# A change to a kernel

A Trainium2 kernel in Tile for eight cores. Each change is traced through the code before it is run; then its result is given, and at the end why.

## The inputs

From the reference program:

~~~python
kernel_name = 'mk_sandwich_d1_jaxref_r8_d74506'
~~~

The reference program's inputs, by name, type and shape, before any split over the cores:

~~~text
L0_attn_x: bfloat16 [16, 256, 128]
L0_attn_w_qkv: bfloat16 [384, 128]
L0_attn_b_qkv: bfloat16 [384]
L0_attn_w_o: bfloat16 [128, 128]
L0_attn_b_o: bfloat16 [128]
L0_ffn_Wqkv: bfloat16 [384, 128]
L0_ffn_bqkv: bfloat16 [384]
L0_ffn_Wo: bfloat16 [128, 128]
L0_ffn_bo: bfloat16 [128]
L0_ffn_g1: bfloat16 [128]
L0_ffn_be1: bfloat16 [128]
L0_ffn_g2: bfloat16 [128]
L0_ffn_be2: bfloat16 [128]
L0_ffn_Wg: bfloat16 [8, 128]
L0_ffn_W1: bfloat16 [8, 128, 512]
L0_ffn_b1: bfloat16 [8, 512]
L0_ffn_W2: bfloat16 [8, 512, 128]
L0_ffn_b2: bfloat16 [8, 128]
~~~

## The kernel

This version passes the check below. Parts that the changes do not touch are left out, as marked.

~~~python
from contextlib import ExitStack
import ml_dtypes
import numpy as np
import concourse.bass as bass
import concourse.tile as tile
from concourse import mybir
from concourse.kernels.custom_comms.mesh import tile_mesh_allgather_device, tile_mesh_alltoall_device
F32 = mybir.dt.float32
BF16 = mybir.dt.bfloat16
F16 = mybir.dt.float16
ALU = mybir.AluOpType
AF = mybir.ActivationFunctionType
AX = mybir.AxisListType
EPS = 1e-5
GROUPS = [list(range(8))]
LN_EXP_SET = 6
LEAD = 5
CAP = 64
def input_shard_spec():
    return {"L0_attn_x": (("core_a", "core_b", "hbm"), None, None)}
def _consts():
    p = np.arange(128)
    eye = np.eye(128)
    pos = p % 8
    bf = np.zeros((128, 7, 128), np.float32)
    bf[:, 0] = eye
    bf[:, 1] = eye - 1.0 / 128
    bf[:, 2] = p[:, None] < p[None, :]
    bf[:, 3] = 1.0
    for r in range(8):
        bf[r, 4] = pos == r
        bf[r, 5] = -30000.0 * (pos != r)
    blk = np.zeros((128, 8, 64), np.float32)
    for r in range(8):
        blk[r, r] = 1.0
    for e in range(2):
        bf[e, 6, 64 * e : 64 * e + 64] = 1.0
    base = np.zeros((128, 2, 8), np.float32)
    base[0] = float(CAP) * np.arange(8)
    bf = np.concatenate([bf.reshape(128, -1), blk.reshape(128, -1), base.reshape(128, -1)], 1)
    f32 = np.zeros((128, 128 + 4 + 4 + 16 + 16), np.float32)
    f32[:, 0:128] = eye - 1.0 / 128
# ... lines 43 to 45 left out
    f32[:, 136:152] = np.tile(float(CAP) * np.arange(8), 2)[None, :]
    f32[:, 152:168] = np.tile(8.0 - np.arange(8), 2)[None, :]
    h = np.zeros((128, 512 + 256), np.float16)
    h[:, :512] = np.arange(512)[None, :]
    h[:, 512:640] = eye
    h[:, 640:768] = 1.0
    return bf.astype(ml_dtypes.bfloat16), f32, h
def kernel(tc: tile.TileContext, ins: dict, outs: list) -> None:
    nc = tc.nc
# ... lines 55 to 57 left out
    cb_d = nc.inline_tensor(cb_np, name="cb")
    cf_d = nc.inline_tensor(cf_np, name="cf")
    ch_d = nc.inline_tensor(ch_np, name="ch")
    V, A, G, T = nc.vector, nc.scalar, nc.gpsimd, nc.tensor
    with (
        tc.tile_pool(name="const", bufs=1) as cp,
        tc.tile_pool(name="work", bufs=1) as wk,
        tc.tile_pool(name="rot", bufs=3) as rot,
        tc.tile_pool(name="psa", bufs=2, space=bass.MemoryType.PSUM) as psa,
        tc.tile_pool(name="psp", bufs=1, space=bass.MemoryType.PSUM) as psp,
        ExitStack() as st1,
    ):
# ... lines 70 to 75 left out
        psb = st1.enter_context(tc.tile_pool(name="psb", bufs=2, space=bass.MemoryType.PSUM))
        def acc(dt=F32, n=512):
            return psa.tile([128, n], dt, name="acc", tag="acc")
        def bank(which, dt=F32, n=512):
            return psp.tile([128, n], dt, name=which, tag=which)
        def wt(shape, dt, name):
            return wk.tile(shape, dt, name=name)
        x0 = wt([128, 4, 128], BF16, "x0")
        nc.sync.dma_start(out=x0[:].rearrange("p b d -> p (b d)"), in_=x[:, :, :].rearrange("s (n b) d -> (s n) (b d)", b=4))
        cb = cp.tile([128, cb_np.shape[1]], BF16, name="cb")
        nc.scalar.dma_start(out=cb[:, 0:256], in_=cb_d[:, 0:256])
        ident, cen, tri, ones_b, mskl, mskr = (cb[:, 128 * k : 128 * k + 128] for k in range(6))
        blk = cb[:, 896 : 896 + 512]
        base16 = cb[:, 1408:1424]
        blkT = cb[:, 768:896]
        wq1 = cp.tile([128, 3, 128], BF16, name="wq1")
        nc.scalar.dma_start(out=wq1[:], in_=ins["L0_attn_w_qkv"][:, :].rearrange("(t p) d -> p t d", p=128))
        brow = cp.tile([12, 128], BF16, name="brow")
        nc.sync.dma_start(out=brow[0:3, :], in_=ins["L0_attn_b_qkv"][:].rearrange("(t p) -> t p", p=128))
        cf = cp.tile([128, cf_np.shape[1]], F32, name="cf")
        G.dma_start(out=cf[:, 128:], in_=cf_d[:, 128:])
        wo1 = cp.tile([128, 128], BF16, name="wo1")
        nc.scalar.dma_start(out=wo1[:], in_=ins["L0_attn_w_o"][:, :])
        nc.sync.dma_start(out=brow[3:6, :], in_=ins["L0_ffn_bqkv"][:].rearrange("(t p) -> t p", p=128))
        wq2 = cp.tile([128, 3, 128], BF16, name="wq2")
        G.dma_start(out=wq2[:], in_=ins["L0_ffn_Wqkv"][:, :].rearrange("(t p) d -> p t d", p=128))
        wo2 = cp.tile([128, 128], BF16, name="wo2")
        G.dma_start(out=wo2[:], in_=ins["L0_ffn_Wo"][:, :])
        wg = cp.tile([8, 128], BF16, name="wg")
        G.dma_start(out=wg[:], in_=ins["L0_ffn_Wg"][:, :])
        G.dma_start(out=cf[:, 0:128], in_=cf_d[:, 0:128])
# ... lines 107 to 109 left out
        gb = cp.tile([128, 4, 128], BF16, name="gb")
        for k, nm in enumerate(("L0_ffn_g1", "L0_ffn_be1", "L0_ffn_g2", "L0_ffn_be2")):
            nc.sync.dma_start(out=gb[:, k, :], in_=ins[nm][:].partition_broadcast(128))
        ch = cp.tile([128, ch_np.shape[1]], F16, name="ch")
        nc.sync.dma_start(out=ch[:], in_=ch_d[:, :])
        iota, ident16, ones16 = ch[:, 0:512], ch[:, 512:640], ch[:, 640:768]
        b1p = cp.tile([128, 4, 128], BF16, name="b1p")
        G.memset(b1p[:], 0.0)
        nc.sync.dma_start(out=b1p[0:8, :, :], in_=ins["L0_ffn_b1"][:, :].rearrange("(k e) (c f) -> (e c) k f", e=2, c=4))
        b2p = cp.tile([128, 4, 128], BF16, name="b2p")
        G.memset(b2p[:], 0.0)
        nc.sync.dma_start(out=b2p[0:2, :, :], in_=ins["L0_ffn_b2"][:, :].rearrange("(k e) d -> e k d", e=2))
        w1 = cp.tile([128, 8, 512], BF16, name="w1")
        nc.sync.dma_start(out=w1[:], in_=ins["L0_ffn_W1"][:, :, :].rearrange("e d f -> d e f"))
        w2 = cp.tile([128, 32, 128], BF16, name="w2")
        nc.sync.dma_start(out=w2[:], in_=ins["L0_ffn_W2"][:, :, :].rearrange("e (c p) d -> p (e c) d", p=128))
        epsc = cp.tile([128, 1], F32, name="epsc")
        V.memset(epsc[:], EPS)
        def moments(src, n, name):
            st = wt([128, n, 6], F32, name + "_st")
            mv = wt([128, n, 2], F32, name + "_mv")
            for b in range(n):
                V.bn_stats(out=st[:, b, :], in_=src[:, b, :])
            for b in range(n):
                V.bn_aggr(out=mv[:, b, :], in_=st[:, b, :])
            return mv
        def rstd(mv, n, name, between=None):
            ln = wt([128, n], F32, name + "_ln")
            rs = wt([128, n], F32, name + "_rs")
            A.activation(out=ln[:], in_=mv[:, :, 1], func=AF.Ln, bias=epsc[:])
            if between:
                between()
            A.activation(out=rs[:], in_=ln[:], func=AF.Exp, scale=-0.5)
            return rs
        def stats(src, n, name):
            mv = moments(src, n, name)
            return mv, rstd(mv, n, name)
        def norm(eng, dst, src, mv, rs, b):
            eng.tensor_scalar(
                out=dst, in0=src, scalar1=mv[:, b, 0:1], scalar2=rs[:, b : b + 1], op0=ALU.subtract, op1=ALU.mult
            )
        turn = iter(range(100))
        def crit(dt=F32, n=512):
            return bank("po%d" % (next(turn) % 2), dt, n)
        a32 = wt([128, 4, 128], F32, "a32")
        a16 = wt([128, 4, 128], BF16, "a16")
        alo = wt([128, 2, 128], BF16, "alo")
        def cpt(shape, dt, name):
            return cp.tile(shape, dt, name=name)
# ... lines 159 to 221 left out
        kT = wt([128, 512], BF16, "kT")
        qb = wt([128, 512], BF16, "qb")
        q4 = wt([128, 4, 512], BF16, "q4")
        vA = wt([128, 4, 16, 9], BF16, "vA")
# ... lines 226 to 228 left out
        wq1T = cp.tile([128, 3, 128], BF16, name="wq1T")
        bc1 = cp.tile([128, 3], F32, name="bc1")
        pieces = prep()
        pqk = {}
        def masked_q(cs):
            for k in range(4):
                V.tensor_scalar(out=q4[:, k, cs], in0=qb[:, cs], scalar1=cf[:, 128 + k : 129 + k], scalar2=None, op0=ALU.mult)
        def qk(s, pq, pk):
            cs = slice(256 * s, 256 * s + 256)
            T.matmul(pq[:, 0:256], lhsT=wq1T[:, 0, :], rhs=aT[:, cs], start=True, stop=True)
            T.matmul(pk[:, 0:256], lhsT=wq1T[:, 1, :], rhs=aT[:, cs], start=True, stop=True)
            A.activation(out=kT[:, cs], in_=pk[:, 0:256], func=AF.Identity, bias=bc1[:, 1:2])
            V.tensor_scalar(out=qb[:, cs], in0=pq[:, 0:256], scalar1=bc1[:, 0:1], scalar2=None, op0=ALU.add)
        def values(s):
            pv = acc()
            for m in range(2):
                t = 2 * s + m
                T.matmul(pv[:, 128 * m : 128 * m + 128], lhsT=aT[:, 128 * t : 128 * t + 128], rhs=wq1T[:, 2, :], start=True, stop=True)
            V.tensor_copy(out=vA[:, 2 * s : 2 * s + 2, :, 0:8], in_=pv[:, 0:256].rearrange("p (t h c) -> p t h c", t=2, h=16))
        def setup():
# ... lines 249 to 266 left out
            big = [psb.tile([128, 1024], F32, name="pqk", tag="big") for _ in range(2)]
            qk(0, big[0], big[1])
            masked_q(slice(0, 128))
            qk(1, crit(), crit())
            values(0)
            scores(0)
            scores(1)
            next(pieces)
            masked_q(slice(256, 384))
            values(1)
            return mv, rs
        SC1 = float(1.0 / np.sqrt(np.float32(128)))
        SC2 = float(1.0 / np.sqrt(32.0))
        sct = {}
        steps = [(s, ip, m) for s in range(2) for ip in range(2) for m in range(2)]
        def scores(n):
            g, (s, ip, m) = n // 8, steps[n % 8]
            sc = sct[n] = psb.tile([128, 1024], F32, name="sc", tag="big")
            for i2 in range(2):
                i = 2 * ip + i2
                T.matmul(
                    sc[:, 512 * i2 : 512 * i2 + 512].rearrange("p (j l) -> p j l", j=4),
                    lhsT=kT[32 * i : 32 * i + 32, 256 * s + 128 * m : 256 * s + 128 * m + 128],
                    rhs=q4[32 * i : 32 * i + 32, :, 256 * s + 128 * g : 256 * s + 128 * g + 128],
                    start=True, stop=True, tile_position=(32 * i, 0),
                )
        hTs, pos = {}, {}
        def heads(g, s):
            po = pos.pop((g, s))
            pov = po[:, 0:144].rearrange("p (h c) -> p h c", h=16)
            rc = wt([128, 16], F32, "rc%d%d" % (g, s))
            V.reciprocal(out=rc[:], in_=pov[:, :, 8])
            hd = wt([128, 16, 8], BF16, "hd%d%d" % (g, s))
            V.tensor_tensor(out=hd[:], in0=pov[:, :, 0:8], in1=rc[:].unsqueeze(2).to_broadcast([128, 16, 8]), op=ALU.mult)
            return hd
        def turn_heads(g, s, hd):
            pt = acc(BF16, 1024)
            T.transpose(pt[:, 0:128], hd[:].rearrange("p h c -> p (h c)"), ident)
            V.tensor_copy(
                out=hTs[g][:].rearrange("p (b s n) -> p s b n", b=2, s=2)[:, s],
                in_=pt[:, 0:128].rearrange("p (b n) -> p b n", b=2),
            )
        def step(n):
            g, (s, ip, m) = n // 8, steps[n % 8]
            if n % 8 == 0:
                hTs[g] = wt([128, 256], BF16, "hT%d" % g)
            if (ip, m) == (0, 0):
                pos[g, s] = bank("po%d" % s)
            e = rot.tile([128, 8, 128], BF16, name="ex", tag="ex")
            A.activation(out=e[:].rearrange("p j l -> p (j l)"), in_=sct.pop(n)[:], func=AF.Exp, scale=SC1)
            if n + 2 < 16:
                scores(n + 2)
            pov = pos[g, s][:, 0:144].rearrange("p (h c) -> p h c", h=16)
            for ij in range(8):
                h = 8 * ip + ij
                T.matmul(
                    pov[:, h, :], lhsT=e[:, ij, :], rhs=vA[:, 2 * s + m, h, :],
                    start=(ip == 0 and m == 0 and ij == 0), stop=(m == 1), skip_group_check=True,
                )
        prs, x1ss, lns = {}, {}, {}
        def residual(part):
            if part == 0:
                prs[1] = bank("po0")
            kw = dict(start=part == 0, stop=False, skip_group_check=True)
            prv = prs[1][:, 0:256].rearrange("p (b d) -> p b d", b=2)
            if part == 0:
                T.matmul(prv, lhsT=ident, rhs=a16[:, 2:4, :], **kw)
            elif part == 1:
                T.matmul(prv, lhsT=ident, rhs=alo[:], **kw)
            else:
                T.matmul(prv, lhsT=ones_b, rhs=bo1p[:].unsqueeze(1).to_broadcast([128, 2, 128]), **kw)
        def project(g):
            if g == 0:
                prs[0] = acc()
            prv = prs[g][:, 0:256].rearrange("p (b d) -> p b d", b=2)
            for b in range(2):
                T.matmul(
                    prv[:, b, :], lhsT=hTs[g][:, 128 * b : 128 * b + 128], rhs=wo1T[:],
                    start=(g == 0), stop=True, skip_group_check=True,
                )
            if g == 0:
                r1 = wt([128, 2, 128], F32, "r1")
                V.tensor_tensor(out=r1[:], in0=prv, in1=a32[:, 0:2, :], op=ALU.add)
                prv = r1
            prs[g] = prv
            lns[g] = moments(prv, 2, "ln1%d" % g)
        def finish1(g, rs):
            x1s = x1ss[g] = wt([128, 2, 128], F32, "x1s%d" % g)
            for b in range(2):
                V.scalar_tensor_tensor(
                    out=x1s[:, b, :], in0=prs[g][:, b, :], scalar=rs[:, b : b + 1], in1=x0[:, 2 * g + b, :], op0=ALU.mult, op1=ALU.add
                )
        def exchange(g, x1s):
            x1 = wt([128, 2, 128], F32, "x1%d" % g)
            tile_mesh_alltoall_device(
                tc, x1[:].rearrange("p b d -> p (b d)"), x1s[:].rearrange("p b d -> p (b d)"),
                pattern="R (s a S) f -> S (R s a) f", sizes={"S": 8, "R": 8, "s": 2, "a": 8}, replica_groups=GROUPS,
            )
            return x1
        g1b, be1b, g2b, be2b = (gb[:, k, :] for k in range(4))
        q2s, v2s = [], []
        for g in range(2):
            q2 = wt([128, 4, 256], BF16, "q2%d" % g)
            G.memset(q2[:], 0.0)
            v2 = wt([128, 2, 4, 33], BF16, "v2%d" % g)
            G.memset(v2[:, :, :, 32:33], 1.0)
            q2s.append(q2)
            v2s.append(v2)
        def gather(g, fin):
            al = wt([128, 8, 256], BF16, "al%d" % g)
            tile_mesh_allgather_device(tc, al[:], fin[:].rearrange("p b d -> p (b d)"), "R p f -> S p R f", replica_groups=GROUPS)
            ov = out[:, :, :].rearrange("s (a R g b) d -> g (s a) R (b d)", R=8, a=8, g=2)[g]
            for k in range(2):
                (nc.sync, nc.gpsimd if g == 0 else nc.scalar)[k].dma_start(out=ov[:, 4 * k : 4 * k + 4], in_=al[:, 4 * k : 4 * k + 4, :])
        def layer2(g, x1s_all):
            N = lambda nm: "%s%d" % (nm, g)
            def bk(tag, dt=F32, n=512):
                if g == 1:
                    return psc[0].tile([128, n], dt, name="cc", tag="cc")
                return acc(dt, n) if tag == "acc" else bank(tag, dt, n)
            ev = V.tensor_copy if g == 0 else A.copy
            x1 = x1s_all[g]
            mv = moments(x1, 2, N("ln2"))
            yield
            rs = rstd(mv, 2, N("ln2"))
            yield
            c16 = wt([128, 2, 128], BF16, N("c16"))
            c32 = wt([128, 2, 128], F32, N("c32"))
            clo = wt([128, 2, 128], BF16, N("clo"))
            for b in range(2):
                norm(V, c16[:, b, :], x1[:, b, :], mv, rs, b)
            for b in range(2):
                norm(G, c32[:, b, :], x1[:, b, :], mv, rs, b)
                G.tensor_tensor(out=clo[:, b, :], in0=c32[:, b, :], in1=c16[:, b, :], op=ALU.subtract)
            pt = bk("acc", BF16, 1024)
            for b in range(2):
                T.transpose(pt[:, 128 * b : 128 * b + 128], c16[:, b, :], ident)
            yield
            cT = wt([128, 256], BF16, N("cT"))
            ev(out=cT[:], in_=pt[:, 0:256])
            yield
            pq = bk("acc")
            T.matmul(pq[:, 0:256], lhsT=wq2T[:, 0, :], rhs=cT[:], start=True, stop=True)
            pk = bk("acc")
            T.matmul(pk[:, 0:256], lhsT=wq2T[:, 1, :], rhs=cT[:], start=True, stop=True)
            yield
            q2, v2 = q2s[g], v2s[g]
            k2 = wt([128, 256], BF16, N("k2"))
            if g == 1:
                A.activation(out=k2[:], in_=pk[:, 0:256], func=AF.Identity, bias=bc[:, 4:5])
            else:
                V.tensor_scalar(out=k2[:], in0=pk[:, 0:256], scalar1=bc[:, 4:5], scalar2=None, op0=ALU.add)
            for h in range(4):
                ps = slice(32 * h, 32 * h + 32)
                if h == 3:
                    A.activation(out=q2[ps, h, :], in_=pq[ps, 0:256], func=AF.Identity, bias=bc[ps, 3:4])
                else:
                    V.tensor_scalar(out=q2[ps, h, :], in0=pq[ps, 0:256], scalar1=bc[ps, 3:4], scalar2=None, op0=ALU.add)
            yield
            pv = bk("acc")
            for b in range(2):
                T.matmul(pv[:, 128 * b : 128 * b + 128], lhsT=cT[:, 128 * b : 128 * b + 128], rhs=wq2T[:, 2, :], start=True, stop=True)
            ev(out=v2[:, :, :, 0:32], in_=pv[:, 0:256].rearrange("p (t h c) -> p t h c", t=2, h=4))
            yield
            po = bk("po1")
            pov = po[:, 0:264].rearrange("p (b h c) -> p b h c", b=2, h=4)
            h2 = wt([128, 2, 128], BF16, N("h2"))
            scs = []
            for b in range(2):
                sc = bk("acc")
                scs.append(sc)
                scv = sc[:].rearrange("p (h q) -> p h q", h=4)
                T.matmul(scv, lhsT=mskl, rhs=mskr.unsqueeze(1).to_broadcast([128, 4, 128]), start=True, stop=False)
                T.matmul(scv, lhsT=k2[:, 128 * b : 128 * b + 128], rhs=q2[:, :, 128 * b : 128 * b + 128], start=False, stop=True)
            yield
            for b in range(2):
                e = rot.tile([128, 4, 128], BF16, name="e2", tag="e2")
                A.activation(out=e[:].rearrange("p h q -> p (h q)"), in_=scs[b][:], func=AF.Exp, scale=SC2)
                for h in range(4):
                    T.matmul(
                        pov[:, b, h, :], lhsT=e[:, h, :], rhs=v2[:, b, h, :],
                        start=(b == 0 and h == 0), stop=True, skip_group_check=True,
                    )
            yield
            rc = wt([128, 2, 4], F32, N("rc2"))
            V.reciprocal(out=rc[:], in_=pov[:, :, :, 32])
            V.tensor_tensor(
                out=h2[:].rearrange("p b (h c) -> p b h c", h=4), in0=pov[:, :, :, 0:32],
                in1=rc[:].unsqueeze(3).to_broadcast([128, 2, 4, 32]), op=ALU.mult,
            )
            pt = bk("acc", BF16, 1024)
            for b in range(2):
                T.transpose(pt[:, 128 * b : 128 * b + 128], clo[:, b, :], ident)
            cTl = wt([128, 256], BF16, N("cTl"))
            ev(out=cTl[:], in_=pt[:, 0:256])
            yield
            pr = bk("po0")
            prv = pr[:, 0:256].rearrange("p (b d) -> p b d", b=2)
            for b in range(2):
                T.matmul(prv[:, b, :], lhsT=ident, rhs=c16[:, b, :], start=(b == 0), stop=False, skip_group_check=True)
                T.matmul(prv[:, b, :], lhsT=ident, rhs=clo[:, b, :], start=False, stop=False, skip_group_check=True)
                T.matmul(prv[:, b, :], lhsT=ones_b, rhs=bo2p[:], start=False, stop=False, skip_group_check=True)
            h2T = wt([128, 2, 128], BF16, N("h2T"))
            pt = bk("acc", BF16, 1024)
            for b in range(2):
                T.transpose(pt[:, 128 * b : 128 * b + 128], h2[:, b, :], ident)
            ev(out=h2T[:].rearrange("p b d -> p (b d)"), in_=pt[:, 0:256])
            yield
            for b in range(2):
                T.matmul(prv[:, b, :], lhsT=h2T[:, b, :], rhs=wo2T[:], start=False, stop=True, skip_group_check=True)
            pg = bk("po1")
            pgv = pg[:, 0:16].rearrange("p (b e) -> p b e", b=2)
            for b in range(2):
                bs = slice(128 * b, 128 * b + 128)
                kw = dict(skip_group_check=True)
                T.matmul(pgv[:, b, :], lhsT=cT[:, bs], rhs=gch[:], start=(b == 0), stop=False, **kw)
                T.matmul(pgv[:, b, :], lhsT=cT[:, bs], rhs=gcl[:], start=False, stop=False, **kw)
                T.matmul(pgv[:, b, :], lhsT=cTl[:, bs], rhs=gch[:], start=False, stop=False, **kw)
# ... lines 485 to 493 left out
            for b in range(2):
                V.scalar_tensor_tensor(out=u[:, b, :], in0=prv[:, b, :], scalar=mv[:, b, 0:1], in1=g1b, op0=ALU.subtract, op1=ALU.mult)
            yield
            lg = wt([128, 2, 8], F32, N("lg"))
            mx = wt([128, 2], F32, N("mx"))
            mi = wt([128, 2], F32, N("mi"))
            oh = wt([128, 2, 8], BF16, N("oh"))
            sl = wt([128, 2, 8], F32, N("sl"))
            slot = wt([128, 2], F32, N("slot"))
            rank8 = cf[:, 152:168].rearrange("p (b e) -> p b e", b=2)
            bc8 = lambda t: t[:].unsqueeze(2).to_broadcast([128, 2, 8])
            for b in range(2):
                V.scalar_tensor_tensor(out=lg[:, b, :], in0=pgv[:, b, :], scalar=rs[:, b : b + 1], in1=lc[:], op0=ALU.mult, op1=ALU.add)
            V.tensor_reduce(out=mx[:], in_=lg[:], axis=AX.X, op=ALU.max)
            for b in range(2):
                V.scalar_tensor_tensor(out=lg[:, b, :], in0=lg[:, b, :], scalar=mx[:, b : b + 1], in1=rank8[:, b, :], op0=ALU.is_ge, op1=ALU.mult)
            yield
            V.tensor_reduce(out=mi[:], in_=lg[:], axis=AX.X, op=ALU.max)
            V.tensor_tensor(out=oh[:], in0=rank8, in1=bc8(mi), op=ALU.is_equal)
            for b in range(2):
                V.scalar_tensor_tensor(out=y16[:, b, :], in0=u[:, b, :], scalar=rs[:, b : b + 1], in1=be1b, op0=ALU.mult, op1=ALU.add)
            yield
            pp = bk("po1")
            ppv = pp[:, 0:16].rearrange("p (b e) -> p b e", b=2)
            T.matmul(pp[:, 0:16], lhsT=ones_b, rhs=base16, start=True, stop=False, skip_group_check=True)
            T.matmul(pp[:, 0:16], lhsT=tri, rhs=oh[:].rearrange("p b e -> p (b e)"), start=False, stop=False, skip_group_check=True)
            T.matmul(ppv[:, 1, :], lhsT=ones_b, rhs=oh[:, 0, :], start=False, stop=True, skip_group_check=True)
            yield
            V.tensor_tensor(out=sl[:], in0=ppv, in1=oh[:], op=ALU.mult)
            V.tensor_reduce(out=slot[:], in_=sl[:], axis=AX.X, op=ALU.add)
            D = wt([128, 2, 512], BF16, N("D"))
            dg = wt([128, 2, 128], F16, N("dg"))
            for b in range(2):
                V.tensor_scalar(out=D[:, b, :], in0=iota, scalar1=slot[:, b : b + 1], scalar2=None, op0=ALU.is_equal)
            for b in range(2):
                G.tensor_scalar(out=dg[:, b, :], in0=ident16, scalar1=slot[:, b : b + 1], scalar2=None, op0=ALU.mult)
            yield
            pd = bk("acc")
            for b in range(2):
                T.matmul(pd[:], lhsT=y16[:, b, :], rhs=D[:, b, :], start=(b == 0), stop=(b == 1))
            yield
            xd = wt([128, 512], BF16, N("xd"))
            A.copy(out=xd[:, 0:256], in_=pd[:, 0:256])
            V.tensor_copy(out=xd[:, 256:512], in_=pd[:, 256:512])
            ps = bk("po1")
            T.matmul(ps[:, 0:256], lhsT=ones16, rhs=dg[:].rearrange("p b t -> p (b t)"), start=True, stop=True)
            yield
            slb = wt([128, 256], F16, N("slb"))
            A.copy(out=slb[:], in_=ps[:, 0:256])
            DT = wt([128, 4, 256], BF16, N("DT"))
            for k in range(4):
                V.tensor_scalar(out=DT[:, k, :], in0=slb[:], scalar1=cf[:, 132 + k : 133 + k], scalar2=None, op0=ALU.is_equal)
            osb = wt([128, 4, 128], BF16, N("osb"))
            pm = bk("po0")
            pmv = pm[:, 0:256].rearrange("p (b d) -> p b d", b=2)
            for b in range(2):
                T.matmul(pmv[:, b, :], lhsT=ident, rhs=y16[:, b, :], start=(b == 0), stop=False, skip_group_check=True)
            hes = {}
            def up(k):
                ph = bk("acc")
                T.matmul(ph[:], lhsT=b1p[:, k, :], rhs=blk, start=True, stop=False, skip_group_check=True)
                for e2 in range(2):
                    e = 2 * k + e2
                    for c in range(4):
                        o = 256 * e2 + 64 * c
                        T.matmul(
                            ph[:, o : o + 64], lhsT=w1[:, e, 128 * c : 128 * c + 128], rhs=xd[:, 64 * e : 64 * e + 64],
                            start=False, stop=(e2 == 1 and c == 3), skip_group_check=True,
                        )
                he = hes[k] = rot.tile([128, 2, 4, 64], BF16, name="he", tag="he")
                hev = he[:].rearrange("p e c t -> p (e c t)")
                A.activation(out=hev, in_=ph[:], func=AF.Relu)
            def down(k):
                po = bk("po1")
                T.matmul(po[:, 0:128], lhsT=blkT, rhs=b2p[:, k, :], start=True, stop=False, skip_group_check=True)
                for c in range(4):
                    for e2 in range(2):
                        T.matmul(
                            po[64 * e2 : 64 * e2 + 64, 0:128], lhsT=hes[k][:, e2, c, :], rhs=w2[:, 4 * (2 * k + e2) + c, :],
                            start=False, stop=(c == 3), tile_position=(0, 64 * e2), skip_group_check=True,
                        )
                (V.tensor_copy if k % 2 else A.copy)(out=osb[:, k, :], in_=po[:, 0:128])
            def combine(k):
                for b in range(2):
                    T.matmul(
                        pmv[:, b, :], lhsT=DT[:, k, 128 * b : 128 * b + 128], rhs=osb[:, k, :],
                        start=False, stop=(k == 3), skip_group_check=True,
                    )
            yield
            up(0)
            up(1)
            yield
            for k in range(4):
                down(k)
                if k + 2 < 4:
                    up(k + 2)
                yield
                if k:
                    combine(k - 1)
            combine(3)
            yield
            z = wt([128, 2, 128], F32, N("z"))
            mv = moments(pmv, 2, N("ln4"))
            yield
            rs = rstd(mv, 2, N("ln4"))
            z4 = wt([128, 2, 128], F32, N("z4"))
            for b in range(2):
                V.scalar_tensor_tensor(out=z[:, b, :], in0=pmv[:, b, :], scalar=mv[:, b, 0:1], in1=g2b, op0=ALU.subtract, op1=ALU.mult)
            yield
            for b in range(2):
                V.scalar_tensor_tensor(out=z4[:, b, :], in0=z[:, b, :], scalar=rs[:, b : b + 1], in1=be2b, op0=ALU.mult, op1=ALU.add)
            mv = moments(z4, 2, N("ln5"))
            yield
            rs = rstd(mv, 2, N("ln5"))
            for b in range(2):
                V.tensor_scalar(out=z4[:, b, :], in0=z4[:, b, :], scalar1=mv[:, b, 0:1], scalar2=None, op0=ALU.subtract)
            yield
            fin = wt([128, 2, 128], BF16, N("fin"))
            for b in range(2):
                V.scalar_tensor_tensor(out=fin[:, b, :], in0=z4[:, b, :], scalar=rs[:, b : b + 1], in1=x1[:, b, :], op0=ALU.mult, op1=ALU.add)
            gather(g, fin)
        x1 = [None, None]
        psc = []
        gens = [layer2(0, x1), layer2(1, x1)]
        ET = mybir.EngineType
        with tc.manual_schedule(engines={ET.PE, ET.Activation, ET.DVE}):
            mv, rs = setup()
            hd = {}
            posts = {
                4: lambda: turn_heads(0, 0, hd[0]),
                8: lambda: turn_heads(0, 1, hd[1]),
                9: lambda: project(0),
                12: lambda: turn_heads(1, 0, hd[2]),
            }
            for n in range(16):
# ... lines 629 to 632 left out
                if n % 4 == 3:
                    hd[n // 4] = heads(n // 8, n // 4 % 2)
                if n < 2:
                    masked_q(slice(256 * n + 128, 256 * n + 256))
                if n < 3:
                    next(pieces, None)
                if n == 0:
                    for b in range(4):
# ... lines 641 to 649 left out
                elif n == 14:
                    residual(0)
                    residual(1)
                    next(pieces, None)
                elif n == 15:
                    residual(2)
                    next(pieces, None)
            next(gens[0])
            turn_heads(1, 1, hd[3])
            next(gens[0])
            project(1)
            next(gens[0])
            rs1 = rstd(lns[1], 2, "ln11")
            next(gens[0])
            finish1(1, rs1)
            x1[1] = exchange(1, x1ss[1])
            for _ in pieces:
                pass
            st1.close()
            psc.append(st1.enter_context(tc.tile_pool(name="psc", bufs=4, space=bass.MemoryType.PSUM)))
            for _ in range(LEAD - 4):
                next(gens[0], None)
            while gens:
                for t in list(gens):
                    try:
                        next(t)
                    except StopIteration:
                        gens.remove(t)
~~~

## The check

Each version is built for the chip and then run in the instruction-level simulator with its race detector on. The run must end, and the outputs must be finite and agree with the reference within bounds. A version can fail by a data race, a semaphore race, a deadlock, NaN or inf, wrong values, a read of memory that it has not written, or a refusal by the build. The simulator fills memory that was never written with NaN and refuses most reads of bytes that still belong to an earlier tile. Tile gives a tile its slot at its first write; tiles of one tag take their slots in the order in which the code first writes them, while other ready work may be reordered; a deadlock over slots is found when the kernel is built.

## Change 1, to the kernel above

~~~diff
--- before.py
+++ after.py
@@ -15,6 +15,7 @@
 GROUPS = [list(range(8))]
 LN_EXP_SET = 6
 LEAD = 5
+BIG = 1e30
 CAP = 64
 def input_shard_spec():
     return {"L0_attn_x": (("core_a", "core_b", "hbm"), None, None)}
@@ -29,7 +30,7 @@
     bf[:, 3] = 1.0
     for r in range(8):
         bf[r, 4] = pos == r
-        bf[r, 5] = -30000.0 * (pos != r)
+        bf[r, 5] = -1e30 * (pos != r)
     blk = np.zeros((128, 8, 64), np.float32)
     for r in range(8):
         blk[r, r] = 1.0
@@ -291,13 +292,14 @@
                     start=True, stop=True, tile_position=(32 * i, 0),
                 )
         hTs, pos = {}, {}
+        rc1, rc2, cm = wt([128, 64], F32, "rc1"), wt([128, 16], F32, "rc2"), wt([128, 2], F32, "cm")
         def heads(g, s):
             po = pos.pop((g, s))
             pov = po[:, 0:144].rearrange("p (h c) -> p h c", h=16)
-            rc = wt([128, 16], F32, "rc%d%d" % (g, s))
-            V.reciprocal(out=rc[:], in_=pov[:, :, 8])
+            rc = rc1[:, 32 * g + 16 * s : 32 * g + 16 * s + 16]
+            V.reciprocal(out=rc, in_=pov[:, :, 8])
             hd = wt([128, 16, 8], BF16, "hd%d%d" % (g, s))
-            V.tensor_tensor(out=hd[:], in0=pov[:, :, 0:8], in1=rc[:].unsqueeze(2).to_broadcast([128, 16, 8]), op=ALU.mult)
+            V.tensor_tensor(out=hd[:], in0=pov[:, :, 0:8], in1=rc.unsqueeze(2).to_broadcast([128, 16, 8]), op=ALU.mult)
             return hd
         def turn_heads(g, s, hd):
             pt = acc(BF16, 1024)
@@ -372,13 +374,56 @@
             G.memset(v2[:, :, :, 32:33], 1.0)
             q2s.append(q2)
             v2s.append(v2)
+        als = {}
         def gather(g, fin):
-            al = wt([128, 8, 256], BF16, "al%d" % g)
-            tile_mesh_allgather_device(tc, al[:], fin[:].rearrange("p b d -> p (b d)"), "R p f -> S p R f", replica_groups=GROUPS)
+            n = 256 + 4 * g
+            al = als[g] = wt([128, 8, n], BF16, "al%d" % g)
+            tile_mesh_allgather_device(tc, al[:], fin[:], "R p f -> S p R f", replica_groups=GROUPS)
             ov = out[:, :, :].rearrange("s (a R g b) d -> g (s a) R (b d)", R=8, a=8, g=2)[g]
             for k in range(2):
-                (nc.sync, nc.gpsimd if g == 0 else nc.scalar)[k].dma_start(out=ov[:, 4 * k : 4 * k + 4], in_=al[:, 4 * k : 4 * k + 4, :])
-        def layer2(g, x1s_all):
+                (nc.sync, nc.gpsimd if g == 0 else nc.scalar)[k].dma_start(out=ov[:, 4 * k : 4 * k + 4], in_=al[:, 4 * k : 4 * k + 4, 0:256])
+        ft = wt([128, 8], F32, "ft")
+        def verdict(dst):
+            for k, (t, op) in enumerate(((rc1, ALU.max), (rc1, ALU.min), (rc2, ALU.max), (rc2, ALU.min))):
+                V.tensor_reduce(out=ft[:, k : k + 1], in_=t[:], axis=AX.X, op=op)
+            tot = ft[:, 4:5]
+            V.tensor_scalar(out=tot, in0=cm[:, 0:1], scalar1=CAP + 0.5, scalar2=None, op0=ALU.is_le)
+            for src, lim, op in (
+                (cm[:, 1:2], CAP + 0.5, ALU.is_le), (ft[:, 0:1], BIG, ALU.is_le), (ft[:, 2:3], BIG, ALU.is_le),
+                (ft[:, 1:2], 1.0 / BIG, ALU.is_ge), (ft[:, 3:4], 1.0 / BIG, ALU.is_ge),
+            ):
+                V.scalar_tensor_tensor(out=tot, in0=src, scalar=float(lim), in1=tot, op0=op, op1=ALU.add)
+            V.tensor_scalar(out=dst, in0=tot, scalar1=5.5, scalar2=None, op0=ALU.is_lt)
+        def softmax_rows(sc, scale):
+            n = sc.shape[1] // 128
+            mx = rot.tile([128, 1], F32, name="smx", tag="smx")
+            V.tensor_reduce(out=mx[:], in_=sc, axis=AX.X, op=ALU.max)
+            V.tensor_scalar(out=mx[:], in0=mx[:], scalar1=-scale, scalar2=None, op0=ALU.mult)
+            e = rot.tile([128, 256], BF16, name="sme", tag="sme")
+            A.activation(out=e[:, 0 : 128 * n], in_=sc, func=AF.Exp, scale=scale, bias=mx[:])
+            pt = acc(BF16, 1024)
+            for k in range(n):
+                T.transpose(pt[:, 128 * k : 128 * k + 128], e[:, 128 * k : 128 * k + 128], ident)
+            eT = rot.tile([128, 2, 128], BF16, name="smT", tag="smT")
+            V.tensor_copy(out=eT[:, 0:n, :], in_=pt[:, 0 : 128 * n].rearrange("p (n q) -> p n q", n=n))
+            return eT
+        def safe_attention1(g, s):
+            po = pos[g, s] = bank("po%d" % s)
+            pov = po[:, 0:144].rearrange("p (h c) -> p h c", h=16)
+            for h in range(16):
+                r = slice(32 * (h // 4), 32 * (h // 4) + 32)
+                sc = psc[0].tile([128, 512], F32, name="cc", tag="cc")
+                T.matmul(
+                    sc[:, 0:256], lhsT=q4[r, h % 4, 256 * s + 128 * g : 256 * s + 128 * g + 128], rhs=kT[r, 256 * s : 256 * s + 256],
+                    start=True, stop=True, tile_position=(32 * (h // 4), 0),
+                )
+                eT = softmax_rows(sc[:, 0:256], SC1)
+                for m in range(2):
+                    T.matmul(
+                        pov[:, h, :], lhsT=eT[:, m, :], rhs=vA[:, 2 * s + m, h, :],
+                        start=(h == 0 and m == 0), stop=(m == 1), skip_group_check=True,
+                    )
+        def layer2(g, x1s_all, safe=False):
             N = lambda nm: "%s%d" % (nm, g)
             def bk(tag, dt=F32, n=512):
                 if g == 1:
@@ -431,15 +476,27 @@
             po = bk("po1")
             pov = po[:, 0:264].rearrange("p (b h c) -> p b h c", b=2, h=4)
             h2 = wt([128, 2, 128], BF16, N("h2"))
+            if safe:
+                for b in range(2):
+                    bs = slice(128 * b, 128 * b + 128)
+                    for h in range(4):
+                        sc = bk("acc")
+                        T.matmul(sc[:, 0:128], lhsT=mskr, rhs=mskl, start=True, stop=False)
+                        T.matmul(sc[:, 0:128], lhsT=q2[:, h, bs], rhs=k2[:, bs], start=False, stop=True)
+                        eT = softmax_rows(sc[:, 0:128], SC2)
+                        T.matmul(
+                            pov[:, b, h, :], lhsT=eT[:, 0, :], rhs=v2[:, b, h, :],
+                            start=(b == 0 and h == 0), stop=True, skip_group_check=True,
+                        )
             scs = []
-            for b in range(2):
+            for b in range(0 if safe else 2):
                 sc = bk("acc")
                 scs.append(sc)
                 scv = sc[:].rearrange("p (h q) -> p h q", h=4)
                 T.matmul(scv, lhsT=mskl, rhs=mskr.unsqueeze(1).to_broadcast([128, 4, 128]), start=True, stop=False)
                 T.matmul(scv, lhsT=k2[:, 128 * b : 128 * b + 128], rhs=q2[:, :, 128 * b : 128 * b + 128], start=False, stop=True)
             yield
-            for b in range(2):
+            for b in range(0 if safe else 2):
                 e = rot.tile([128, 4, 128], BF16, name="e2", tag="e2")
                 A.activation(out=e[:].rearrange("p h q -> p (h q)"), in_=scs[b][:], func=AF.Exp, scale=SC2)
                 for h in range(4):
@@ -448,11 +505,11 @@
                         start=(b == 0 and h == 0), stop=True, skip_group_check=True,
                     )
             yield
-            rc = wt([128, 2, 4], F32, N("rc2"))
-            V.reciprocal(out=rc[:], in_=pov[:, :, :, 32])
+            rc = rc2[:, 8 * g : 8 * g + 8].rearrange("p (b h) -> p b h", b=2)
+            V.reciprocal(out=rc, in_=pov[:, :, :, 32])
             V.tensor_tensor(
                 out=h2[:].rearrange("p b (h c) -> p b h c", h=4), in0=pov[:, :, :, 0:32],
-                in1=rc[:].unsqueeze(3).to_broadcast([128, 2, 4, 32]), op=ALU.mult,
+                in1=rc.unsqueeze(3).to_broadcast([128, 2, 4, 32]), op=ALU.mult,
             )
             pt = bk("acc", BF16, 1024)
             for b in range(2):
@@ -518,81 +575,102 @@
             T.matmul(pp[:, 0:16], lhsT=ones_b, rhs=base16, start=True, stop=False, skip_group_check=True)
             T.matmul(pp[:, 0:16], lhsT=tri, rhs=oh[:].rearrange("p b e -> p (b e)"), start=False, stop=False, skip_group_check=True)
             T.matmul(ppv[:, 1, :], lhsT=ones_b, rhs=oh[:, 0, :], start=False, stop=True, skip_group_check=True)
+            for b in range(2):
+                T.matmul(pp[:, 16:24], lhsT=ones_b, rhs=oh[:, b, :], start=False, stop=(b == 1), skip_group_check=True)
+            if safe:
+                T.matmul(pp[:, 32:48], lhsT=tri, rhs=oh[:].rearrange("p b e -> p (b e)"), start=False, stop=False, skip_group_check=True)
+                T.matmul(pp[:, 40:48], lhsT=ones_b, rhs=oh[:, 0, :], start=False, stop=True, skip_group_check=True)
+                place = wt([128, 2], F32, N("place"))
+                V.tensor_tensor(out=sl[:], in0=pp[:, 32:48].rearrange("p (b e) -> p b e", b=2), in1=oh[:], op=ALU.mult)
+                V.tensor_reduce(out=place[:], in_=sl[:], axis=AX.X, op=ALU.add)
             yield
             V.tensor_tensor(out=sl[:], in0=ppv, in1=oh[:], op=ALU.mult)
             V.tensor_reduce(out=slot[:], in_=sl[:], axis=AX.X, op=ALU.add)
-            D = wt([128, 2, 512], BF16, N("D"))
-            dg = wt([128, 2, 128], F16, N("dg"))
-            for b in range(2):
-                V.tensor_scalar(out=D[:, b, :], in0=iota, scalar1=slot[:, b : b + 1], scalar2=None, op0=ALU.is_equal)
-            for b in range(2):
-                G.tensor_scalar(out=dg[:, b, :], in0=ident16, scalar1=slot[:, b : b + 1], scalar2=None, op0=ALU.mult)
-            yield
-            pd = bk("acc")
-            for b in range(2):
-                T.matmul(pd[:], lhsT=y16[:, b, :], rhs=D[:, b, :], start=(b == 0), stop=(b == 1))
-            yield
-            xd = wt([128, 512], BF16, N("xd"))
-            A.copy(out=xd[:, 0:256], in_=pd[:, 0:256])
-            V.tensor_copy(out=xd[:, 256:512], in_=pd[:, 256:512])
-            ps = bk("po1")
-            T.matmul(ps[:, 0:256], lhsT=ones16, rhs=dg[:].rearrange("p b t -> p (b t)"), start=True, stop=True)
-            yield
-            slb = wt([128, 256], F16, N("slb"))
-            A.copy(out=slb[:], in_=ps[:, 0:256])
-            DT = wt([128, 4, 256], BF16, N("DT"))
-            for k in range(4):
-                V.tensor_scalar(out=DT[:, k, :], in0=slb[:], scalar1=cf[:, 132 + k : 133 + k], scalar2=None, op0=ALU.is_equal)
-            osb = wt([128, 4, 128], BF16, N("osb"))
-            pm = bk("po0")
-            pmv = pm[:, 0:256].rearrange("p (b d) -> p b d", b=2)
-            for b in range(2):
-                T.matmul(pmv[:, b, :], lhsT=ident, rhs=y16[:, b, :], start=(b == 0), stop=False, skip_group_check=True)
-            hes = {}
-            def up(k):
-                ph = bk("acc")
-                T.matmul(ph[:], lhsT=b1p[:, k, :], rhs=blk, start=True, stop=False, skip_group_check=True)
-                for e2 in range(2):
-                    e = 2 * k + e2
+            if not safe:
+                V.tensor_reduce(out=cm[:, g : g + 1], in_=pp[:, 16:24], axis=AX.X, op=ALU.max)
+            for rnd in range(4 if safe else 1):
+                sr = slot
+                if safe:
+                    sr, ok = wt([128, 2], F32, N("sr")), wt([128, 2], F32, N("ok"))
+                    V.tensor_scalar(out=ok[:], in0=place[:], scalar1=float(CAP * rnd), scalar2=None, op0=ALU.is_ge)
+                    V.tensor_scalar(out=sr[:], in0=place[:], scalar1=float(CAP * rnd + CAP), scalar2=None, op0=ALU.is_lt)
+                    V.tensor_tensor(out=ok[:], in0=ok[:], in1=sr[:], op=ALU.mult)
+                    V.tensor_scalar(out=sr[:], in0=slot[:], scalar1=float(-CAP * rnd - 600), scalar2=None, op0=ALU.add)
+                    V.tensor_tensor(out=sr[:], in0=sr[:], in1=ok[:], op=ALU.mult)
+                    V.tensor_scalar(out=sr[:], in0=sr[:], scalar1=600.0, scalar2=None, op0=ALU.add)
+                D = wt([128, 2, 512], BF16, N("D"))
+                dg = wt([128, 2, 128], F16, N("dg"))
+                for b in range(2):
+                    V.tensor_scalar(out=D[:, b, :], in0=iota, scalar1=sr[:, b : b + 1], scalar2=None, op0=ALU.is_equal)
+                for b in range(2):
+                    G.tensor_scalar(out=dg[:, b, :], in0=ident16, scalar1=sr[:, b : b + 1], scalar2=None, op0=ALU.mult)
+                yield
+                pd = bk("acc")
+                for b in range(2):
+                    T.matmul(pd[:], lhsT=y16[:, b, :], rhs=D[:, b, :], start=(b == 0), stop=(b == 1))
+                yield
+                xd = wt([128, 512], BF16, N("xd"))
+                A.copy(out=xd[:, 0:256], in_=pd[:, 0:256])
+                V.tensor_copy(out=xd[:, 256:512], in_=pd[:, 256:512])
+                ps = bk("po1")
+                T.matmul(ps[:, 0:256], lhsT=ones16, rhs=dg[:].rearrange("p b t -> p (b t)"), start=True, stop=True)
+                yield
+                slb = wt([128, 256], F16, N("slb"))
+                A.copy(out=slb[:], in_=ps[:, 0:256])
+                DT = wt([128, 4, 256], BF16, N("DT"))
+                for k in range(4):
+                    V.tensor_scalar(out=DT[:, k, :], in0=slb[:], scalar1=cf[:, 132 + k : 133 + k], scalar2=None, op0=ALU.is_equal)
+                osb = wt([128, 4, 128], BF16, N("osb"))
+                if rnd == 0:
+                    pm = bk("po0")
+                    pmv = pm[:, 0:256].rearrange("p (b d) -> p b d", b=2)
+                    for b in range(2):
+                        T.matmul(pmv[:, b, :], lhsT=ident, rhs=y16[:, b, :], start=(b == 0), stop=False, skip_group_check=True)
+                hes = {}
+                def up(k):
+                    ph = bk("acc")
+                    T.matmul(ph[:], lhsT=b1p[:, k, :], rhs=blk, start=True, stop=False, skip_group_check=True)
+                    for e2 in range(2):
+                        e = 2 * k + e2
+                        for c in range(4):
+                            o = 256 * e2 + 64 * c
+                            T.matmul(
+                                ph[:, o : o + 64], lhsT=w1[:, e, 128 * c : 128 * c + 128], rhs=xd[:, 64 * e : 64 * e + 64],
+                                start=False, stop=(e2 == 1 and c == 3), skip_group_check=True,
+                            )
+                    he = hes[k] = rot.tile([128, 2, 4, 64], BF16, name="he", tag="he")
+                    hev = he[:].rearrange("p e c t -> p (e c t)")
+                    A.activation(out=hev, in_=ph[:], func=AF.Relu)
+                def down(k):
+                    po = bk("po1")
+                    T.matmul(po[:, 0:128], lhsT=blkT, rhs=b2p[:, k, :], start=True, stop=False, skip_group_check=True)
                     for c in range(4):
-                        o = 256 * e2 + 64 * c
+                        for e2 in range(2):
+                            T.matmul(
+                                po[64 * e2 : 64 * e2 + 64, 0:128], lhsT=hes[k][:, e2, c, :], rhs=w2[:, 4 * (2 * k + e2) + c, :],
+                                start=False, stop=(c == 3), tile_position=(0, 64 * e2), skip_group_check=True,
+                            )
+                    (V.tensor_copy if k % 2 else A.copy)(out=osb[:, k, :], in_=po[:, 0:128])
+                def combine(k):
+                    for b in range(2):
                         T.matmul(
-                            ph[:, o : o + 64], lhsT=w1[:, e, 128 * c : 128 * c + 128], rhs=xd[:, 64 * e : 64 * e + 64],
-                            start=False, stop=(e2 == 1 and c == 3), skip_group_check=True,
+                            pmv[:, b, :], lhsT=DT[:, k, 128 * b : 128 * b + 128], rhs=osb[:, k, :],
+                            start=False, stop=(k == 3), skip_group_check=True,
                         )
-                he = hes[k] = rot.tile([128, 2, 4, 64], BF16, name="he", tag="he")
-                hev = he[:].rearrange("p e c t -> p (e c t)")
-                A.activation(out=hev, in_=ph[:], func=AF.Relu)
-            def down(k):
-                po = bk("po1")
-                T.matmul(po[:, 0:128], lhsT=blkT, rhs=b2p[:, k, :], start=True, stop=False, skip_group_check=True)
-                for c in range(4):
-                    for e2 in range(2):
-                        T.matmul(
-                            po[64 * e2 : 64 * e2 + 64, 0:128], lhsT=hes[k][:, e2, c, :], rhs=w2[:, 4 * (2 * k + e2) + c, :],
-                            start=False, stop=(c == 3), tile_position=(0, 64 * e2), skip_group_check=True,
-                        )
-                (V.tensor_copy if k % 2 else A.copy)(out=osb[:, k, :], in_=po[:, 0:128])
-            def combine(k):
-                for b in range(2):
-                    T.matmul(
-                        pmv[:, b, :], lhsT=DT[:, k, 128 * b : 128 * b + 128], rhs=osb[:, k, :],
-                        start=False, stop=(k == 3), skip_group_check=True,
-                    )
-            yield
-            up(0)
-            up(1)
-            yield
-            for k in range(4):
-                down(k)
-                if k + 2 < 4:
-                    up(k + 2)
                 yield
-                if k:
-                    combine(k - 1)
-            combine(3)
-            yield
-            z = wt([128, 2, 128], F32, N("z"))
+                up(0)
+                up(1)
+                yield
+                for k in range(4):
+                    down(k)
+                    if k + 2 < 4:
+                        up(k + 2)
+                    yield
+                    if k:
+                        combine(k - 1)
+                combine(3)
+                yield
+                z = wt([128, 2, 128], F32, N("z"))
             mv = moments(pmv, 2, N("ln4"))
             yield
             rs = rstd(mv, 2, N("ln4"))
@@ -608,9 +686,13 @@
             for b in range(2):
                 V.tensor_scalar(out=z4[:, b, :], in0=z4[:, b, :], scalar1=mv[:, b, 0:1], scalar2=None, op0=ALU.subtract)
             yield
-            fin = wt([128, 2, 128], BF16, N("fin"))
-            for b in range(2):
-                V.scalar_tensor_tensor(out=fin[:, b, :], in0=z4[:, b, :], scalar=rs[:, b : b + 1], in1=x1[:, b, :], op0=ALU.mult, op1=ALU.add)
+            fin = wt([128, 256 + 4 * g], BF16, N("fin"))
+            if g == 1:
+                verdict(fin[:, 256:257])
+            for b in range(2):
+                V.scalar_tensor_tensor(
+                    out=fin[:, 128 * b : 128 * b + 128], in0=z4[:, b, :], scalar=rs[:, b : b + 1], in1=x1[:, b, :], op0=ALU.mult, op1=ALU.add
+                )
             gather(g, fin)
         x1 = [None, None]
         psc = []
@@ -675,3 +757,24 @@
                         next(t)
                     except StopIteration:
                         gens.remove(t)
+        fl, fi = wt([128, 1], BF16, "fl"), wt([1, 1], mybir.dt.int32, "fi")
+        V.tensor_reduce(out=fl[:], in_=als[1][:, :, 256], axis=AX.X, op=ALU.max)
+        pf = acc()
+        T.matmul(pf[0:1, 0:1], lhsT=fl[:], rhs=ones_b[:, 0:1], start=True, stop=True)
+        V.tensor_copy(out=fi[:], in_=pf[0:1, 0:1])
+        bad = nc.values_load(fi[0:1, 0:1], min_val=0, max_val=128)
+        with tc.If(bad > 0):
+            for g in range(2):
+                hTs[g] = wt([128, 256], BF16, "hT%d" % g)
+                for s in range(2):
+                    safe_attention1(g, s)
+                    turn_heads(g, s, heads(g, s))
+                if g == 1:
+                    for part in range(3):
+                        residual(part)
+                project(g)
+                finish1(g, rstd(lns[g], 2, "ln1%d" % g))
+                x1[g] = exchange(g, x1ss[g])
+            for g in range(2):
+                for _ in layer2(g, x1, safe=True):
+                    pass
~~~

### Trace

1. The hunks, in order.
 - Constants: `BIG = 1e30`; mask rows `bf[r, 5]` go from -30000 to -1e30.
 - `heads`: separate `rc%d%d` tiles become slices of `rc1` [128,64]; new `rc2` [128,16] and `cm` [128,2].
 - `gather`: `al` gets width 256 + 4g, `fin[:]` is now two-dimensional, and the output DMAs take `0:256`.
 - New `verdict`, `softmax_rows` (tags `smx`, `sme`, `smT`, plus `acc`) and `safe_attention1` (`cc`, `po0`, `po1`).
 - `layer2`: argument `safe`, count matmuls into `pp[:, 16:24]`, `pp[:, 32:48]` when safe, and the expert part inside `for rnd`.
 - `fin`: [128, 256 + 4g], with a flag in column 256 for g = 1.
 - Tail: reduce the flags, matmul, `values_load`, and `tc.If(bad > 0)` around a repeat.

2. Mask. `T.matmul(scv, lhsT=mskl, rhs=mskr...)` sums over r the product (pos k == r) · (-1e30 · (pos q != r)). Equal positions give 0, and others give one -1e30 among zeros. The value is finite in bf16 and in fp32. Adding a score leaves it -1e30, and `AF.Exp` with `scale=SC2` sees about -1.8e29, which gives 0. No inf arises.

3. `rc1`. Does every column have a writer before `verdict` reads `rc1`? Slices `32*g + 16*s` start at 0, 16, 32 and 48, each 16 wide, so all 64 columns are written by the four `heads` calls. These run in the n loop, before either generator reaches its end. `rc2` takes 0:8 for g = 0 and 8:16 for g = 1. Group 0 leads group 1, so both halves are written before group 1's `verdict`. `rc.unsqueeze(2)` acts on a [128,16] pattern, and `rc.unsqueeze(3)` on [128,2,4]; both broadcasts keep their shapes.

4. `cm` and `pp`. The first matmul on `pp[:, 0:16]` has `start=True`, which the Trainium skill's PSUM page says clears the written bits of the whole 2 KiB bank on the quadrants written. `pp[:, 16:24]` then gets `start=False` for b = 0 (bit clear, overwrite) and b = 1 (add). It holds per-expert counts. The safe-only `pp[:, 32:48]` behaves likewise, and 40:48 is added once more. `cm[:, g : g + 1]` is reduced from 16:24 after those matmuls, so it holds the largest count. Both `cm` columns exist before `verdict`.

5. `verdict` arithmetic. The first `tensor_scalar` gives 1 when cm0 ≤ 64.5; five `scalar_tensor_tensor` lines add one each. Six passes give 6, and `is_lt 5.5` yields 0. Columns `ft` 0 to 3 are written by the loop and column 4 by the first comparison; 5 to 7 are never read. All operands are SBUF on VectorE.

6. The `rnd` loop in the normal path. `range(1)` runs once with `sr = slot`. The body is the old one, with the same tags and yields. `pm` is made at rnd 0. The new matmuls on PE need only `oh`, already needed by their neighbours, and the new reduce on DVE sits between `slot` and `D`. Under `manual_schedule` no instruction is placed ahead of its producer, and the additions need no slot that a later instruction frees, so no cycle forms.

7. The loop when safe. Rounds 0 to 3 reuse `D`, `dg`, `xd`, `slb`, `DT`, `osb`, `sr` and `ok` with one slot each. Every earlier tile has its last reader in its own round (`combine(3)` reads `DT` and `osb`), so the next first write waits on finished work. `pm` lives across rounds in `po0`, or in one of four `cc` slots; the rest hold at most two `ph` and one `po`. `z` made in rounds 0 to 2 is never written and takes no slot. Place 70 fails `is_lt` in round 0, giving sr = 600, outside iota's 0 to 511; in round 1 it gives slot − 64.

8. `safe_attention1`. Head h uses partitions 32·(h//4) and mask h%4. The fast path has h = 8·ip + 4·i2 + j with i = 2·ip + i2, so h = 4i + j, which agrees. `pov` opens with start at h = 0, m = 0. `softmax_rows` holds one `acc` at a time; scores lie in `cc`, output in `po0` or `po1`. Transposes write bf16 into a bf16 tile. Last trip h = 15: partitions 96:128, mask 3.

9. Tail operands. `fl` is a max over eight bf16 flags, an exact operation; whether a builder check dislikes a bf16 reduce output is not shown. `pf[0:1, 0:1]` is K = 128, M = 1, N = 1, and its value is an integer up to 128. VectorE reads PSUM and writes int32. Every core sees the same gathered flags, so all cores take the same branch. Since the earlier kernel matched with slots of 64, the flag is likely 0. `tc.If` with mesh exchanges in it depends on builder behaviour not printed.

10. `fin` for g = 1. It is `wt([128, 256 + 4 * g], ...)`, that is [128,260]. Who writes columns 256 to 259?
 - `verdict(fin[:, 256:257])` writes column 256 only: `V.tensor_scalar(out=dst, ...)` with dst one column wide.
 - The loop writes `128*b : 128*b + 128`: 0:128 for b = 0 and 128:256 for b = 1.
 - No memset of `fin` is added, and tag `fin1` in pool `work` has one slot with no earlier tile of that name.
 So columns 257, 258 and 259 (6 bytes on each of 128 partitions) have no writer on any schedule.

11. Who reads them? `tile_mesh_allgather_device(tc, al[:], fin[:], "R p f -> S p R f", ...)` passes all of `fin[:]`, with f = 260 matching `al[:]` [128,8,260]. The gather therefore reads 260 columns per partition and sends three never-written ones to eight cores. For g = 0 the width is 256 and all of it is written.

12. Do the unwritten columns reach a result? The output DMAs stop at `0:256`, and the tail reads only `als[1][:, :, 256]`. They end in columns 257:260 of `al1` and go no further, so output values are not spoiled. What remains is the read itself: the check names a read of memory that was not written as a failure, and those bytes are the NaN fill. Only a simulator that ignores copied padding would let it by.

13. Space. `al1` grows by 64 bytes, and the three rotating tags add about 3 KiB per partition. PSUM keeps two `acc`, two `po` and four `cc` banks, eight in all.

14. Weighing. The read in step 11 occurs on every core and every schedule, before the tail and whichever way the branch goes. The conditional with exchanges inside is a lesser, unproved risk. The forecast is a read of never-written memory at group 1's allgather, with a pass possible if moving the fill by DMA is not checked.

Verdict before the run: it reads memory that it has not written, or goes out of bounds (chance of passing: 30 in 100).

### Result

The version read memory that it had not written, or went out of bounds.

~~~text
concourse.bass_interp.WorkerFailure: Worker process crashed during simulation: 1 (exit code 1), 2 (exit code 1), 3 (exit code 1), 4 (exit code 1), 5 (exit code 1)
Worker 1 raised RuntimeError: Attempt to read data for sbuf tensor fin1_1196 (id: 190) accessed memory that's partially uninitialized
(The other workers' errors are in this exception's `raised`, and on stderr.)
~~~

## Trying a fix

Step 10 found this fault: the message's `fin1_1196` (id 190) is the [128, 260] `fin` of g = 1, and "partially uninitialized" fits its columns 257 to 259, which step 11's allgather reads. Worker 1 reports it; workers 2 to 5 crashed too.

~~~diff
--- before.py
+++ after.py
@@ -689,4 +689,5 @@
             fin = wt([128, 256 + 4 * g], BF16, N("fin"))
             if g == 1:
+                V.memset(fin[:, 257:260], 0.0)
                 verdict(fin[:, 256:257])
             for b in range(2):
~~~

The memset gives columns 257 to 259 a writer; with `verdict` at 256 and the loop at 0:256, all 260 columns are written before the gather. It adds no tile and no bytes, and its columns overlap no other write. The build already got through the tail, but `values_load` and the conditional around the exchanges may not yet have been simulated on every core, so a hidden race or semaphore fault there is the main risk. Chance of passing: 72 in 100.

The patched version passed the check.

The run confirms that giving columns 257 to 259 a writer closes the read; the patched version was not run on a chip. It is a cure: zeros are now sent where unwritten bytes were. It adds one small VectorE write and gives up no part of the change. The arm's second call of `layer2` goes through the same lines, so the memset mends this fault there too. Whether the run took that arm is not shown.

## Why change 1 failed

The check decides the case: it names a read of memory that the version has not written as a failure, and the result shows that it holds when an allgather takes the source too, even for bytes that no receiver uses. In the kernel before the change `fin` was [128, 2, 128] and its two b trips wrote it in full.

On a chip the three columns would carry stale bytes into `al1` columns 257 to 259. The output DMAs stop at `0:256` and the tail reads only `als[1][:, :, 256]`, so by the printed code no result would change (not run): only the checker objects.

The trace in hindsight. Steps 10 and 11 decided the case and hold, and step 12 rightly kept the effect out of the outputs. The result settles the doubt in step 12, since the fill is checked when the gather moves it. Steps 9 and 14 left the `tc.If` with exchanges open as builder behaviour. The patched version keeps that branch and passes, so the branch builds and a run with it passes. Whether the run took the arm is not shown, so the arm's own results stay open. Step 9's "the flag is likely 0" was a guess.

To carry over. When a tile that is sent whole by a collective is widened to carry a flag, count the columns written against the columns sent, padding included, even if no receiver uses the padding.
